# Hand-over of destination scores from PSUM, the setup semaphores, and the opening of the layer-0 edge pass

A Trainium2 kernel in raw Bass, reviewed for correctness before it was run.

## The reference

~~~python
import numpy as np
import jax
import jax.numpy as jnp
def _softmax(x, axis=-1):
    return jax.nn.softmax(x, axis=axis)
def _gelu(x):
    return jax.nn.gelu(x, approximate=True)
def _silu(x):
    return jax.nn.silu(x)
def _sigmoid(x):
    return jax.nn.sigmoid(x)
def _layernorm(x, axis=-1, eps=1e-05):
    m = jnp.mean(x, axis=axis, keepdims=True)
    v = jnp.var(x, axis=axis, keepdims=True)
    return (x - m) / jnp.sqrt(v + eps)
def _scatter_add(tgt, idx, src, axis=0):
    return tgt.at[idx].add(src)
def _segment_sum(src, seg, n):
    return jax.ops.segment_sum(src, seg, n)
kernel_name = 'mk_gnn_resnorm_d2_gnn_r32_fd75a5'
def setup_inputs(seed: int=0):
    np.random.seed(seed)
    _w = jnp.asarray
    def _rec_inputs():
        import jax
        import jax.numpy as jnp
        _gk = jax.random.key(seed)
        x = -0.0003713 + 1 * jax.random.normal(jax.random.fold_in(_gk, 1), (3125, 256), jnp.float32)
        _s = jax.random.randint(jax.random.fold_in(_gk, 2), (25000,), 0, 3125, jnp.int32)
        _d = jax.random.randint(jax.random.fold_in(_gk, 3), (25000,), 0, 3125, jnp.int32)
        _loop = jnp.arange(3125, dtype=jnp.int32)
        src = jnp.concatenate([_s, _d, _loop])
        dst = jnp.concatenate([_d, _s, _loop])
        _o = jnp.argsort(dst, stable=True)
        src = src[_o]
        dst = dst[_o]
        edge_type_200 = jax.random.randint(jax.random.fold_in(_gk, 12), (53125,), 0, 200, jnp.int32)
        return (x, src, dst, edge_type_200)
    x, src, dst, edge_type_200 = _rec_inputs()
    def _L0_gnn_setup():
        import jax, jax.numpy as jnp
        import numpy as np
        N, D, E, R = (50000, 256, 20000, 200)
        if __name__ == '__main__':
            out = reference(**setup_inputs())
            print(out.shape, out.dtype)
        key = jax.random.key(seed)
        ks = jax.random.split(key, 12)
        def xavier(k, shape, gain=np.sqrt(2.0)):
            fan_in, fan_out = (shape[0], shape[1])
            bound = gain * np.sqrt(6.0 / (fan_in + fan_out))
            return jax.random.uniform(k, shape, jnp.float32, -bound, bound)
        return {'h': jax.random.normal(ks[0], (N, D), jnp.float32), 'rel_emb': jax.random.normal(ks[1], (R, D), jnp.float32) * 0.1, 'weight_neighbor': xavier(ks[2], (D, D)), 'a': xavier(ks[3], (3 * D, 1)), 'W3': xavier(ks[4], (3 * D, 3 * D)), 'loop_weight': xavier(ks[5], (D, D)), 'evolve_loop_weight': xavier(ks[6], (D, D)), 'src': jax.random.randint(ks[7], (E,), 0, N, jnp.int32), 'dst': jax.random.randint(ks[8], (E,), 0, N, jnp.int32), 'etype': jax.random.randint(ks[9], (E,), 0, R, jnp.int32)}
    _L0_gnn_all = _L0_gnn_setup()
    _L0_gnn_in = {k: v for k, v in _L0_gnn_all.items() if k in ('rel_emb', 'weight_neighbor', 'a', 'W3', 'loop_weight', 'evolve_loop_weight')}
    del _L0_gnn_all
    def _L1_gnn_setup():
        import jax, jax.numpy as jnp
        import numpy as np
        N = 3125
        E = 50000
        IN_FEATS = 256
        OUT_FEATS = 256
        MAXK = 32
        def _maxk(x, k):
            _, idx = jax.lax.top_k(x, k)
            rows = jnp.arange(x.shape[0])[:, None]
            mask = jnp.zeros_like(x).at[rows, idx].set(1.0)
            return x * mask
        key = jax.random.key(seed)
        k1, k2, k3, k4, k5 = jax.random.split(key, 5)
        feat = jax.random.normal(k1, (N, IN_FEATS), dtype=jnp.float32)
        W_self = jax.random.normal(k2, (IN_FEATS, OUT_FEATS), dtype=jnp.float32) * (1.0 / np.sqrt(IN_FEATS))
        W_neigh = jax.random.normal(k3, (IN_FEATS, OUT_FEATS), dtype=jnp.float32) * (1.0 / np.sqrt(IN_FEATS))
        src = jax.random.randint(k4, (E,), 0, N, dtype=jnp.int64)
        dst = jax.random.randint(k5, (E,), 0, N, dtype=jnp.int64)
        return {'feat': feat, 'W_self': W_self, 'W_neigh': W_neigh, 'src': src, 'dst': dst}
    _L1_gnn_all = _L1_gnn_setup()
    _L1_gnn_in = {k: v for k, v in _L1_gnn_all.items() if k in ('W_self', 'W_neigh')}
    del _L1_gnn_all
    return {'x': x, 'src': src, 'dst': dst, 'edge_type_200': edge_type_200, 'L0_gnn_rel_emb': _L0_gnn_in['rel_emb'], 'L0_gnn_weight_neighbor': _L0_gnn_in['weight_neighbor'], 'L0_gnn_a': _L0_gnn_in['a'], 'L0_gnn_W3': _L0_gnn_in['W3'], 'L0_gnn_loop_weight': _L0_gnn_in['loop_weight'], 'L0_gnn_evolve_loop_weight': _L0_gnn_in['evolve_loop_weight'], 'L1_gnn_W_self': _L1_gnn_in['W_self'], 'L1_gnn_W_neigh': _L1_gnn_in['W_neigh']}
def reference(x, src, dst, edge_type_200, L0_gnn_rel_emb, L0_gnn_weight_neighbor, L0_gnn_a, L0_gnn_W3, L0_gnn_loop_weight, L0_gnn_evolve_loop_weight, L1_gnn_W_self, L1_gnn_W_neigh):
    import jax
    import jax.numpy as jnp
    def _L0_gnn_ref(h, rel_emb, weight_neighbor, a, W3, loop_weight, evolve_loop_weight, src, dst, etype):
        import jax, jax.numpy as jnp
        import numpy as np
        N, D, E, R = (50000, 256, 20000, 200)
        if __name__ == '__main__':
            out = reference(**setup_inputs())
            print(out.shape, out.dtype)
        n, d = h.shape
        e = src.shape[0]
        in_deg = jax.ops.segment_sum(jnp.ones((e,), h.dtype), dst, num_segments=n)
        loop_message = jnp.where((in_deg > 0)[:, None], h @ loop_weight, h @ evolve_loop_weight)
        W = (W3 @ a)[:, 0]
        w_src, w_dst, w_rel = (W[:d], W[d:2 * d], W[2 * d:])
        rel_e = rel_emb[etype]
        score = h[src] @ w_src + h[dst] @ w_dst + rel_e @ w_rel
        alpha = jnp.exp(jax.nn.leaky_relu(score))[:, None]
        alpha = alpha / jnp.sum(alpha, axis=1, keepdims=True)
        msg = (h[src] + rel_e) @ weight_neighbor * alpha
        agg = jax.ops.segment_sum(msg, dst, num_segments=n)
        node_repr = jax.nn.relu(agg) + loop_message
        return node_repr
    def _L1_gnn_ref(feat, W_self, W_neigh, src, dst):
        import jax, jax.numpy as jnp
        import numpy as np
        N = 3125
        E = 50000
        IN_FEATS = 256
        OUT_FEATS = 256
        MAXK = 32
        def _maxk(x, k):
            _, idx = jax.lax.top_k(x, k)
            rows = jnp.arange(x.shape[0])[:, None]
            mask = jnp.zeros_like(x).at[rows, idx].set(1.0)
            return x * mask
        n = feat.shape[0]
        h_self = feat @ W_self
        h_neigh = feat @ W_neigh
        h_sparse = _maxk(h_neigh, MAXK)
        msg = h_sparse[src]
        summed = jax.ops.segment_sum(msg, dst, num_segments=n)
        deg = jax.ops.segment_sum(jnp.ones((src.shape[0],), dtype=feat.dtype), dst, num_segments=n)
        neigh = summed / jnp.maximum(deg, 1.0)[:, None]
        return h_self + neigh
    x = _layernorm(x + _L0_gnn_ref(x, L0_gnn_rel_emb, L0_gnn_weight_neighbor, L0_gnn_a, L0_gnn_W3, L0_gnn_loop_weight, L0_gnn_evolve_loop_weight, src, dst, edge_type_200), axis=-1)
    x = _layernorm(x + _L1_gnn_ref(x, L1_gnn_W_self, L1_gnn_W_neigh, src, dst), axis=-1)
    return x
_drawn_inputs = setup_inputs
def setup_inputs(seed=0):
    import zlib
    import numpy as np
    out = dict(_drawn_inputs(seed))
    spreads = {}
    factors = {}
    for name, (base, spread) in spreads.items():
        noise = np.random.default_rng([zlib.crc32(name.encode()), seed]).standard_normal(out[name].shape)
        drawn = base * np.exp(spread * noise) if base else spread * noise
        out[name] = jnp.asarray(drawn.astype(out[name].dtype))
    for name, factor in factors.items():
        out[name] = (out[name] * factor).astype(out[name].dtype)
    return out
~~~

## The kernel before

This version passed the check below.

Parts that the change does not touch are left out, as marked.

~~~python
from contextlib import ExitStack
import concourse.bass as bass
from concourse import mybir
def gnn_two_layers(nc, x, src, dst, etype, rel_emb, w_neighbor, a, w3, loop_w, evolve_w, w_self, w_neigh, out):
    f32, i32, bf16 = mybir.dt.float32, mybir.dt.int32, mybir.dt.bfloat16
    ALU, ACT, AX = mybir.AluOpType, mybir.ActivationFunctionType, mybir.AxisListType
    RMAX = bass.bass_isa.ReduceOp.max
    P = 128
    N, D = x.shape
    E = src.shape[0]
    R = rel_emb.shape[0]
    KD = D // P
    NT = -(-N // P)
    TAIL = N - (NT - 1) * P
    NPAD = NT * P
    EFULL = E // P
    EREM = E - EFULL * P
    GT = 8
    SLOTS = 4
    NG = -(-(EFULL + 1) // (GT * SLOTS)) * SLOTS
    ITERS = NG // SLOTS
    NE = NG * GT
    LOOK = 2
    RC = 4
    RP = NE // RC
    STAGES = NG + LOOK
    ROW0 = 272
    NACC = N + P
    TOPK = 32
    EPS = 1e-5
    LOWEST = -3.4028234663852886e38
    MAXPASS = NT
    X0 = 4
    score_bank = (0, 1, 2, 4, 5, 6, 0)
    LT = max(NT, 2 * ITERS)
    SC = 512
    table0 = nc.dram_tensor("table0", (NPAD, ROW0), f32).ap()
    table1 = nc.dram_tensor("table1", (NPAD, D), f32).ap()
    ctx = ExitStack()
    with ctx:
        def sb(name, shape, dt=f32):
            return ctx.enter_context(nc.sbuf_tensor(name, shape, dt))
        def sem(name):
            return ctx.enter_context(nc.semaphore(name))
# ... lines 45 to 51 left out
        sums = sb("sums", [P, 4, NACC])
        dst_score = sb("dst_score", [P, NACC])
        rel_score = sb("rel_score", [P, R])
        rows = sb("rows", [P, SLOTS, GT, ROW0])
# ... lines 56 to 131 left out
        ps = [ctx.enter_context(nc.psum_tensor(f"ps{b}", [P, 512], f32)) for b in range(8)]
# ... lines 133 to 143 left out
        s_w3a = sem("s_w3a")
        s_dscore = sem("s_dscore")
        s_dscore_sb = sem("s_dscore_sb")
        s_w = sem("s_w")
        s_w_plus = sem("s_w_plus")
# ... lines 149 to 157 left out
        s_relp = sem("s_relp")
        s_setup = sem("s_setup")
        s_xs = sem("s_xs")
        s_xt = sem("s_xt")
# ... lines 162 to 193 left out
        class Layer:
            def __init__(self, tag):
                self.base = sem(f"base_ready{tag}")
                self.staged = sem(f"staged{tag}")
                self.allowed = sem(f"allowed{tag}")
# ... lines 199 to 210 left out
                self.summed = sem(f"summed{tag}")
                self.added = sem(f"added{tag}")
        L0, L1 = Layer("0"), Layer("1")
        def over_tiles(eng, step, head=4):
# ... lines 215 to 275 left out
        def _(pool):
            for k, pad in enumerate((N, 0, 0)):
                pool.memset(edge_rows[:, k, RC - 1, :], pad).then_inc(s_pads, 1)
            pool.memset(rel_sb, 0.0).then_inc(s_pads, 1)
            pool.memset(x_sb[:, NT - 1:LT, :], 0.0).then_inc(s_pads, 1)
            pool.memset(ident[:], 0.0).then_inc(s_ident, 1)
            pool.iota(iota_i, pattern=[[1, 256]], base=0, channel_multiplier=0).then_inc(s_ones, 1)
            pool.wait_ge(s_ident, 1)
            pool.affine_select(out=ident[:], in_=ident[:], compare_op=ALU.not_equal, fill=1.0, base=0,
                               pattern=[[-1, P]], channel_multiplier=1).then_inc(s_ident, 1)
            pool.memset(dst_score[:, NPAD:NACC], 0.0).then_inc(s_zero, 1)
            pool.memset(sums[:], 0.0).then_inc(s_zero, 1)
            if LT > NT:
                pool.memset(xT[:, :, NPAD:LT * P], 0.0).then_inc(s_zero, 1)
            pool.wait_ge(s_span, 1)
            pool.partition_all_reduce(span[:].rearrange("p a g -> p (a g)"),
# ... lines 292 to 309 left out
            def gather(L, table, width):
                with pool.Fori(0, n_pass) as p:
                    with pool.Fori(0, ITERS) as it:
                        for s in range(SLOTS):
                            g = it * SLOTS + s
                            if L is L0 and s == 2:
                                pool.wait_ge(s_setup, 1)
                            pool.wait_ge(L.staged, p * STAGES + g + 1)
                            pool.wait_ge(L.summed, p * NG + g + 1)
                            pool.sem_inc(L.allowed, 1)
                            for k in range(GT):
                                pool.indirect_dma_start(
# ... lines 322 to 337 left out
            over_tiles(pool, middle)
            pool.wait_ge(s_acc, NT)
            pool.memset(sums[:, 0:KD, :], 0.0).then_inc(s_rezero, 1)
            for f in range(4):
                pool.wait_ge(s_t1[f], 16 * len(range(f, NT, 4)))
            gather(L1, table1, D)
        @block.scalar
        def _(act):
            def first_copy_in(T, u):
                if known(T, lambda t: t == X0):
                    act.wait_ge(s_x[3], 16)
                if known(T, lambda t: t == 2 * X0):
                    act.wait_ge(s_x[1], 16 * ((NT - 1 - 2 * X0) // 2))
                    act.wait_ge(s_x[2], 16)
                free_of(act, s_xt, T)
                nc.scalar.copy(xs[:, u, :], x_sb[:, bass.ds(T, 1), :].rearrange("p t f -> p (t f)")
                               ).then_inc(s_xs, 1)
            def first_transposed(T, u):
                act.wait_ge(s_xt, T + 1)
                free_of(act, s_tab_ps, T)
                free_of(act, s_xT, T)
                nc.scalar.copy(xTs[:, u, :, :].rearrange("p c n -> p (c n)"), ps[6 + u][:, 0:D]).then_inc(s_xTs, 1)
            def first(T, u, before, f, before4):
                if not known(T, lambda t: t + 1 >= NT):
                    first_transposed(T + 1, 1 - u)
                if known(T, lambda t: t == 2 * X0 - 2):
                    first_copy_in(2 * X0, 0)
                if not known(T, lambda t: t + 3 == 2 * X0 or t + 3 >= NT):
                    first_copy_in(T + 3, 1 - u)
            act.wait_ge(s_eps, 1)
            nc.scalar.activation(eps_t[:], ones[:, 0:1], ACT.Identity, scale=EPS)
            act.wait_ge(s_pads, 3)
            for k, e in enumerate((dst, src, etype)):
                whole = (RC - 1) * RP * P
                act.dma_start(edge_rows[:, k, 0:RC - 1, :],
                              e[0:whole].rearrange("(c r i) -> r c i", c=RC - 1, i=P)).then_inc(s_edges, 16)
                more = EFULL - (RC - 1) * RP
                act.dma_start(edge_rows[0:more, k, RC - 1, :],
                              e[whole:EFULL * P].rearrange("(r i) -> r i", i=P)).then_inc(s_edges, 16)
                act.dma_start(edge_rows[more:more + 1, k, RC - 1, 0:EREM],
                              e[EFULL * P:E].rearrange("(r i) -> r i", r=1)).then_inc(s_edges, 16)
            act.wait_ge(s_x[0], 16)
            first_copy_in(0, 0)
            first_copy_in(1, 1)
            first_transposed(0, 0)
            first_copy_in(2, 0)
            over_tiles(act, first, head=2 * X0)
            def stage(L, s, g):
                nc.scalar.copy(idx_slot[s][:], idx_tab[:, bass.ds(g * GT, GT)])
                nc.scalar.copy(tab_slot[:, s, :, :], tabs[:, :, bass.ds(g * GT, GT)]).then_inc(L.staged, 1)
            def stage_first(L, p):
                act.wait_ge(L.base, p + 1)
                for g in range(LOOK):
                    stage(L, g, g)
            act.wait_ge(s_passes, 1)
            n_pass = act.value_load(passes_i[0:1, 0:1], min_val=1, max_val=MAXPASS)
            stage_first(L0, 0)
            act.wait_ge(s_dscore, 1)
            for b in range(3):
                nc.scalar.copy(dst_score[:, b * SC:(b + 1) * SC], ps[score_bank[b]][:, :])
            act.drain()
            act.sem_inc(s_dscore_sb, 1)
            act.wait_ge(s_dscore, 2)
            for b in range(3, 5):
                nc.scalar.copy(dst_score[:, b * SC:(b + 1) * SC], ps[score_bank[b]][:, :])
            act.drain()
            act.sem_inc(s_dscore_sb, 1)
            def loop_in(T):
                nc.scalar.copy(loop_xT, xT[:, :, tile_cols(T)]).then_inc(s_loop_in, 1)
            def loop_out(T):
                act.wait_ge(s_loop_ps, T + 1)
                nc.scalar.copy(x_sb[:, bass.ds(T, 1), :].rearrange("p t f -> p (t f)"), ps[2][:, 0:D])
                nc.scalar.copy(xT[:, :, tile_cols(T)], ps[2][:, D:2 * D].rearrange("p (c n) -> p c n", c=KD))
            def edge_pass(p, messages):
                with act.Fori(0, ITERS) as it:
                    for s in range(SLOTS):
                        g = it * SLOTS + s
                        act.wait_ge(L0.score, p * NG + g + 1)
                        nc.scalar.activation(sc[:, s % 2, 2, :], sc[:, s % 2, 1, :], ACT.Exp).then_inc(L0.alpha, 1)
                        act.wait_ge(L0.summed, p * NG + g + SLOTS - 1)
                        stage(L0, (s + LOOK) % SLOTS, g + LOOK)
                        act.wait_ge(L0.staged, p * STAGES + g + 1)
                        for k in range(GT):
                            nc.scalar.activation(hot_rel[:, s % 2, k, 0:R], iota[:, 0:R], ACT.Abs,
                                                 bias=tab_slot[:, s, 2, k:k + 1])
                        act.drain()
                        nc.scalar.activation(hot_rel[:, s % 2, :, 0:R], hot_rel[:, s % 2, :, 0:R], ACT.Relu,
                                             bias=ones[:, 0:1], scale=-1.0).then_inc(L0.hot_rel, 1)
                        if messages and s % 2 == 0:
                            loop_in(it * 2 + s // 2)
                        act.wait_ge(L0.hot_dst, p * NG + g + 1)
                        nc.scalar.copy(hot_dst_b[:, s % 2, :, :], hot_dst[:, s % 2, :, :]).then_inc(L0.hot_dst_b, 1)
                        if messages and s % 2 == 1:
                            loop_out(it * 2 + s // 2)
                stage_first(L0, p + 1)
            act.wait_ge(s_dscore, 3)
            edge_pass(0, True)
            with act.If(n_pass > 1):
                with act.Fori(1, n_pass) as p:
                    edge_pass(p, False)
            act.end_ifs()
            def copy_sums(T, u):
                free_of(act, s_agg, T)
                nc.scalar.copy(acc_s[:, u, :, :], sums[:, :, tile_cols(T)]).then_inc(s_acc, 1)
            def parts(T, u):
                act.wait_ge(s_mask, T + 1)
                nc.scalar.activation(yb[:, u, 0, :], x_sb[:, bass.ds(T, 1), :].rearrange("p t f -> p (t f)"),
                                     ACT.Identity, scale=has_edges[:, u, 0:1])
                nc.scalar.activation(yb[:, u, 1, :].rearrange("p (c n) -> p c n", c=KD), xT[:, :, tile_cols(T)],
                                     ACT.Identity, scale=has_edges[:, u, 1:2])
                nc.scalar.activation(yb[:, u, 2, :], ps[0 + u][:, 0:D], ACT.Relu).then_inc(s_parts, 1)
            def deviation(T, u):
                act.wait_ge(s_var, T + 1)
                nc.scalar.activation(col[:, u, 0:1], mv[:, u, 1:2], ACT.Sqrt, bias=eps_t[:]).then_inc(s_std, 1)
            def neighbours_out(T, u, f):
                act.wait_ge(s_l1, T + 1)
                if not known(T, lambda t: t < 4):
                    act.wait_ge(s_sparse, T - 3)
                nc.scalar.copy(hn[:, f, :], ps[6 + u][:, D:2 * D]).then_inc(s_hn, 1)
            def residual_out(T, u):
                nc.scalar.copy(x_sb[:, bass.ds(T, 1), :].rearrange("p t f -> p (t f)"), ps[6 + u][:, 0:D]
                               ).then_inc(s_res, 1)
            def middle(T, u, before, f, before4):
                act.wait_ge(s_rstd, T + 1)
                nc.scalar.activation(x1s[:, u, :], yb[:, u, 3, :], ACT.Identity, bias=col[:, u, 2:3],
                                     scale=col[:, u, 1:2]).then_inc(s_x1, 1)
                act.wait_ge(s_x1t, T + 1)
                free_of(act, s_l1, T)
                nc.scalar.copy(x1Ts[:, u, :], ps[4 + u][:, 0:D]).then_inc(s_x1T, 1)
                if not known(T, lambda t: t + 2 >= NT):
                    parts(T + 2, u)
                if not known(T, lambda t: t + 1 >= NT):
                    deviation(T + 1, 1 - u)
                if not known(T, lambda t: t == 0):
                    neighbours_out(T - 1, 1 - u, (f - 1) % 4)
                    residual_out(T - 1, 1 - u)
                if not known(T, lambda t: t + 4 >= NT):
                    copy_sums(T + 4, u)
            nc.scalar.activation(root[:], ones[:, 0:1], ACT.Sqrt)
            act.wait_ge(L0.added, n_pass * (NG + 1) + 1)
            for T in range(2):
                copy_sums(T, T)
            for T in range(2):
                parts(T, T)
                copy_sums(T + 2, T)
            deviation(0, 0)
            stage_first(L1, 0)
            over_tiles(act, middle, head=5)
            neighbours_out(NT - 1, (NT - 1) % 2, (NT - 1) % 4)
            residual_out(NT - 1, (NT - 1) % 2)
            with act.Fori(0, n_pass) as p:
                with act.Fori(0, ITERS) as it:
                    for s in range(SLOTS):
# ... lines 491 to 494 left out
            def copy_last(T, f):
                if not known(T, lambda t: t < 4):
                    act.wait_ge(s_fagg, T - 3)
                nc.scalar.copy(acc_last[:, f, :, :], sums[:, 0:KD, tile_cols(T)]).then_inc(s_facc, 1)
            def write_out(T, u, f, before4):
                act.wait_ge(s_frstd, T + 1)
# ... lines 501 to 504 left out
            def last(T, u, before, f, before4):
# ... lines 506 to 509 left out
                if not known(T, lambda t: t == 0):
                    write_out(T - 1, 1 - u, (f - 1) % 4, before4 - (f == 0))
            act.wait_ge(L1.added, n_pass * (NG + 1) + 1)
            for T in range(3):
                copy_last(T, T)
# ... lines 515 to 517 left out
        def _(pe):
            pe.sem_inc(L0.summed, SLOTS)
            pe.sem_inc(L1.summed, SLOTS)
            def transpose_edges():
                pe.wait_ge(s_edge_f, 1)
# ... lines 523 to 526 left out
                last.then_inc(s_edge_t, 1)
            def transpose_x(T, u):
                pe.wait_ge(s_xs, T + 1)
                free_of(pe, s_xTs, T)
                for c in range(KD):
                    last = nc.tensor.transpose(ps[6 + u][:, c * P:(c + 1) * P], xs[:, u, c * P:(c + 1) * P], ident[:])
                last.then_inc(s_xt, 1)
            def first(T, u, before, f, before4):
                early = not known(T, lambda t: 2 * X0 - 2 <= t < 2 * X0)
                if early and not known(T, lambda t: t + 2 >= NT):
                    transpose_x(T + 2, u)
                pe.wait_ge(s_xTs, T + 1)
                free_of(pe, s_tab_sb, T)
                for c in range(KD):
                    last = nc.tensor.matmul(ps[0 + u][:, 0:D + 1], xTs[:, u, c, :], w_tab[:, c, :],
                                            start=(c == 0), stop=(c == KD - 1))
                last.then_inc(s_tab_ps, 1)
                if known(T, lambda t: t == 5):
                    transpose_edges()
                if not early:
                    transpose_x(T + 2, u)
            pe.wait_ge(s_ident, 2)
            transpose_x(0, 0)
            transpose_x(1, 1)
            pe.wait_ge(s_wn, 16)
            pe.wait_ge(s_wsrc, 1)
            over_tiles(pe, first, head=2 * X0)
            pe.wait_ge(s_xT, NT)
            pe.wait_ge(s_rel, 32)
            for r in range(2):
                for c in range(KD):
                    last = nc.tensor.transpose(ps[7][:, (2 * c + r) * P:(2 * c + r + 1) * P],
                                               rel_sb[:, r, c * P:(c + 1) * P], ident[:])
            last.then_inc(s_relT, 1)
            pe.wait_ge(s_wvec, 1)
            pe.wait_ge(s_tab_sb, NT)
            pe.wait_ge(s_span, 1)
            def dst_scores(blocks):
                for b in blocks:
                    n = min(NPAD, (b + 1) * SC) - b * SC
                    for c in range(KD):
                        last = nc.tensor.matmul(ps[score_bank[b]][:, 0:n], wd_bc[:, c, :],
                                                xT[:, c, b * SC:b * SC + n], start=(c == 0), stop=(c == KD - 1))
                last.then_inc(s_dscore, 1)
            dst_scores(range(3))
            pe.wait_ge(s_relT_sb, 1)
            for c in range(KD):
                nc.tensor.matmul(ps[7][:, 0:R], wr_bc[:, c, :], relT[:, c, 0:R],
                                 start=(c == 0), stop=(c == KD - 1))
            for r in range(2):
                for c in range(KD):
                    last = nc.tensor.matmul(ps[3][:, r * D:(r + 1) * D], relT[:, c, r * P:(r + 1) * P],
                                            w_tab[:, c, 0:D], start=(c == 0), stop=(c == KD - 1))
            last.then_inc(s_relp, 1)
            dst_scores(range(3, 5))
            pe.wait_ge(s_dscore_sb, 1)
            dst_scores(range(5, 7))
            pe.wait_ge(s_setup, 2)
            pe.wait_ge(s_passes, 1)
            n_pass = pe.value_load(passes_i[0:1, 0:1], min_val=1, max_val=MAXPASS)
            def loop_messages(T):
                pe.wait_ge(s_loop_in, T + 1)
                for c in range(KD):
                    last = nc.tensor.matmul(ps[2][:, :], loop_xT[:, c, :], w_loops[:, c, :],
                                            start=(c == 0), stop=(c == KD - 1))
                last.then_inc(s_loop_ps, 1)
            def edge_pass(p, messages):
                with pe.Fori(0, ITERS) as it:
                    for s in range(SLOTS):
                        g = it * SLOTS + s
                        if messages and s % 2 == 1:
                            loop_messages(it * 2 + s // 2)
                        pe.wait_ge(L0.added, p * (NG + 1) + g + 1)
                        pe.wait_ge(L0.hot_dst, p * NG + g + 1)
                        for q in range(KD):
                            for k in range(GT):
                                nc.tensor.matmul(ps[s % 2][:, q * P:(q + 1) * P], rows[:, s, k, q * P:(q + 1) * P],
                                                 hot_dst[:, s % 2, k, :], start=(k == 0), stop=(k == GT - 1))
                        pe.wait_ge(L0.hot_rel, p * NG + g + 1)
                        pe.wait_ge(L0.hot_dst_b, p * NG + g + 1)
                        for r in range(2):
                            for k in range(GT):
                                last = nc.tensor.matmul(ps[s % 2][:, (KD + r) * P:(KD + r + 1) * P],
                                                        hot_rel[:, s % 2, k, r * P:(r + 1) * P],
                                                        hot_dst_b[:, s % 2, k, :], start=(k == 0), stop=(k == GT - 1))
                        last.then_inc(L0.summed, 1)
            pe.wait_ge(s_w_plus, 1)
            edge_pass(0, True)
            with pe.If(n_pass > 1):
                with pe.Fori(1, n_pass) as p:
                    edge_pass(p, False)
            pe.end_ifs()
            def node_products(T, u):
                pe.wait_ge(s_acc, T + 1)
                if not known(T, lambda t: t < 2):
                    pe.wait_ge(s_parts, T - 1)
                for r in range(2):
                    nc.tensor.matmul(ps[0 + u][:, 0:D + 1], acc_s[:, u, KD + r, :], rel_tab[:, r, :],
                                     start=(r == 0), stop=False)
                for c in range(KD):
                    last = nc.tensor.matmul(ps[0 + u][:, c * P:(c + 1) * P], acc_s[:, u, c, :], ident[:],
                                            start=False, stop=(c == KD - 1))
                last.then_inc(s_agg, 1)
            def middle(T, u, before, f, before4):
                pe.wait_ge(s_x1, T + 1)
                free_of(pe, s_x1T, T)
                for c in range(KD):
                    last = nc.tensor.transpose(ps[4 + u][:, c * P:(c + 1) * P], x1s[:, u, c * P:(c + 1) * P], ident[:])
                last.then_inc(s_x1t, 1)
                if not known(T, lambda t: t + 3 >= NT):
                    node_products(T + 3, 1 - u)
                pe.wait_ge(s_x1T, T + 1)
                free_of(pe, s_res, T)
                for c in range(KD):
                    last = nc.tensor.matmul(ps[6 + u][:, :], x1Ts[:, u, c * P:(c + 1) * P], w_l1[:, c, :],
# ... lines 642 to 648 left out
            with pe.Fori(0, n_pass) as p:
                with pe.Fori(0, ITERS) as it:
                    for s in range(SLOTS):
                        g = it * SLOTS + s
                        pe.wait_ge(L1.added, p * (NG + 1) + g + 1)
                        pe.wait_ge(L1.hot_dst, p * NG + g + 1)
                        pe.wait_ge(L1.gathered[s], (p * ITERS + it + 1) * GT * 16)
# ... lines 656 to 670 left out
        def _(dve):
            V = nc.vector
            def settle():
                dve.drain()
            V.memset(ones[:], 1.0).then_inc(s_eps, 1)
            V.memset(tab_out[:], 0.0)
# ... lines 677 to 696 left out
            def edge_spans():
# ... lines 698 to 700 left out
                V.tensor_reduce(span_in[:, 1, :], dst_f[:].rearrange("p (g k) -> p g k", k=GT), AX.X, ALU.max)
                V.tensor_reduce(base_cur[:], dst_f[:].rearrange("p (g k) -> p g k", k=GT), AX.X, ALU.min)
                settle()
                V.tensor_scalar(span_in[:, 0, :], base_cur[:], -1.0, None, ALU.mult).then_inc(s_span, 1)
            def count_passes():
                dve.wait_ge(s_spanned, 1)
                V.tensor_tensor(base_cur[:], span[:, 0, :], span[:, 1, :], ALU.add)
                settle()
                V.reduce_max(flags[:, 0:1], base_cur[:], AX.X)
                settle()
                V.tensor_scalar(flags[:, 1:2], flags[:, 0:1], float(P), None, ALU.is_ge)
                V.tensor_scalar(flags[:, 2:3], flags[:, 0:1], float(P), None, ALU.is_lt)
                settle()
                V.tensor_scalar(passes_i[:], flags[:, 1:2], float(MAXPASS - 1), 1.0, ALU.mult, ALU.add)
                V.tensor_scalar(base0[:], span[:, 0, :], flags[:, 2:3], -1.0, ALU.mult, ALU.mult)
                settle()
                V.sem_inc(s_passes, 1)
            def set_windows(L):
                V.tensor_copy(base_i[:, 1:1 + NG], base_cur[:])
                V.tensor_tensor(tabs[:, 0, 0:NE].rearrange("p (g k) -> p g k", k=GT),
                                dst_f[:].rearrange("p (g k) -> p g k", k=GT),
                                base_cur[:].unsqueeze(2).broadcast_to([P, NG, GT]), ALU.subtract)
                settle()
                dve.sem_inc(L.base, 1)
            def begin_layer(L):
                V.tensor_copy(base_cur[:], base0[:])
                settle()
                set_windows(L)
            def first(T, u, before, f, before4):
                dve.wait_ge(s_xTs, T + 1)
                V.tensor_copy(xT[:, :, tile_cols(T)], xTs[:, u, :, :]).then_inc(s_xT, 1)
                dve.wait_ge(s_tab_ps, T + 1)
                if not known(T, lambda t: t < 4):
                    dve.wait_ge(s_t0[f], before4 * 16)
                V.tensor_copy(tab_out[:, f, 0:D + 1], ps[0 + u][:, 0:D + 1]).then_inc(s_tab_sb, 1)
                if known(T, lambda t: t == 4):
                    edge_floats()
                if known(T, lambda t: t == 6):
                    edge_tables()
                if known(T, lambda t: t == 7):
                    edge_spans()
                if known(T, lambda t: t == NT - 5):
                    count_passes()
                    begin_layer(L0)
            over_tiles(dve, first, head=2 * X0)
            dve.wait_ge(s_w3a, 3)
            V.tensor_reduce(w_vec[:, KD:6], w3_rest[:, :, 0:3 * D // 4], AX.X, ALU.add)
            settle()
            for c in range(KD):
                V.tensor_scalar(wd_bc[:, c, :], ones[:], w_vec[:, 2 + c:3 + c], None, ALU.mult)
                last = V.tensor_scalar(wr_bc[:, c, :], ones[:], w_vec[:, 4 + c:5 + c], None, ALU.mult)
            last.then_inc(s_wvec, 1)
            dve.wait_ge(s_relT, 1)
            V.tensor_copy(relT.rearrange("p c r -> p (c r)"), ps[7][:, :]).then_inc(s_relT_sb, 1)
            dve.wait_ge(s_relp, 1)
            V.tensor_copy(rel_score[:], ps[7][:, 0:R])
            V.memset(rel_tab[:, :, D:D + 1], 1.0)
            V.tensor_copy(rel_tab[:, :, 0:D], ps[3][:, :].rearrange("p (r f) -> p r f", r=2)).then_inc(s_setup, 1)
            dve.wait_ge(s_dscore, 3)
            for b in range(5, 7):
                n = min(NPAD, (b + 1) * SC) - b * SC
                last = V.tensor_copy(dst_score[:, b * SC:b * SC + n], ps[score_bank[b]][:, 0:n])
            last.then_inc(s_setup, 1)
            dve.wait_ge(s_dscore_sb, 2)
            for f in range(4):
                dve.wait_ge(s_t0[f], 16 * len(range(f, NT, 4)))
            dve.wait_ge(s_zero, 2)
            dve.sem_inc(L0.added, 1)
            dve.sem_inc(L1.added, 1)
            n_pass = dve.value_load(passes_i[0:1, 0:1], min_val=1, max_val=MAXPASS)
            def window_before(g):
                return dve.value_load(base_i[0:1, bass.ds(g, 1)], min_val=0, max_val=N)
            def add_window(L, p, g, s, width, base):
                dve.wait_ge(L.added, p * (NG + 1) + g + 1)
                dve.wait_ge(L.summed, p * NG + g + SLOTS)
                win = sums[:, 0:width, bass.ds(base, P)]
                V.tensor_tensor(win, win, ps[(s + 1) % 2][:, 0:width * P].rearrange("p (q n) -> p q n", n=P),
                                ALU.add).then_inc(L.added, 1)
            def end_pass(L, p):
                dve.wait_ge(L.staged, (p + 1) * STAGES)
                V.tensor_scalar(base_cur[:], base_cur[:], float(P), None, ALU.add)
                settle()
                set_windows(L)
            def window_base(g):
                return dve.value_load(base_i[0:1, bass.ds(g + 1, 1)], min_val=0, max_val=N)
            def look_up(base, b, s, k, which):
                if which == "dst":
                    return V.scalar_tensor_tensor(out=products_d[:, k, :], in0=iota[:, 0:P],
                                                  scalar=tab_slot[:, s, 0, k:k + 1],
                                                  in1=dst_score[:, bass.ds(base, P)], op0=ALU.is_equal,
                                                  op1=ALU.mult, accum_out=score_dst[:, b, k:k + 1])
                return V.scalar_tensor_tensor(out=products_r[:, k, :], in0=iota[:, 0:R],
                                              scalar=tab_slot[:, s, 1, k:k + 1], in1=rel_score[:],
                                              op0=ALU.is_equal, op1=ALU.mult, accum_out=score_rel[:, b, k:k + 1])
            with dve.Fori(0, n_pass) as p:
                dve.wait_ge(L0.added, p * (NG + 1) + 1)
                V.memset(ps[1][:, :], 0.0)
                settle()
                base = window_base(0)
                dve.wait_ge(L0.staged, p * STAGES + 1)
                for which in ("dst", "rel"):
                    for k in range(GT):
                        last = look_up(base, 0, 0, k, which)
                last.then_inc(L0.looked_up, 1)
                with dve.Fori(0, ITERS) as it:
                    for s in range(SLOTS):
                        g = it * SLOTS + s
                        b, b1, s1 = s % 2, (s + 1) % 2, (s + 1) % SLOTS
                        base = window_base(g + 1)
                        nth = dve.snap(p * NG + g + 1)
                        looked = dve.snap(p * (NG + 1) + g + 1)
                        dve.wait_ge(L0.staged, p * STAGES + g + 2)
                        dve.wait_ge(L0.looked_up, looked)
                        look_up(base, b1, s1, 0, "dst")
                        V.tensor_tensor(sc[:, b, 0, :], score_dst[:, b, :], score_rel[:, b, :],
                                        ALU.add).then_inc(L0.joined, 1)
                        look_up(base, b1, s1, 1, "dst")
                        dve.wait_ge(L0.gathered[s], (p * ITERS + it + 1) * GT * 16)
                        dve.wait_ge(L0.joined, nth)
                        V.tensor_tensor(sc[:, b, 0, :], sc[:, b, 0, :], rows[:, s, :, D], ALU.add).then_inc(L0.scored, 1)
                        look_up(base, b1, s1, 2, "dst")
                        dve.wait_ge(L0.scored, nth)
                        V.scalar_tensor_tensor(out=sc[:, b, 1, :], in0=sc[:, b, 0, :], scalar=0.01,
                                               in1=sc[:, b, 0, :], op0=ALU.mult, op1=ALU.max).then_inc(L0.score, 1)
                        for k in (3, 4):
                            look_up(base, b1, s1, k, "dst")
                        dve.wait_ge(L0.alpha, nth)
                        V.tensor_scalar(sc[:, b, 3, :], sc[:, b, 2, :], 0.25, None, ALU.mult).then_inc(L0.quarter, 1)
                        look_up(base, b1, s1, 5, "dst")
                        dve.wait_ge(L0.quarter, nth)
                        V.reciprocal(sc[:, b, 4, :], sc[:, b, 3, :]).then_inc(L0.inverse, 1)
                        look_up(base, b1, s1, 6, "dst")
                        dve.wait_ge(L0.inverse, nth)
                        V.tensor_tensor(sc[:, b, 5, :], sc[:, b, 3, :], sc[:, b, 4, :], ALU.mult).then_inc(L0.weight, 1)
                        look_up(base, b1, s1, 7, "dst")
                        dve.wait_ge(L0.summed, p * NG + g + SLOTS - 1)
                        dve.wait_ge(L0.weight, nth)
                        for k in range(GT):
                            last = V.tensor_scalar(hot_dst[:, b, k, :], iota[:, 0:P], tab_slot[:, s, 0, k:k + 1],
                                                   sc[:, b, 5, k:k + 1], ALU.is_equal, ALU.mult)
                        last.then_inc(L0.hot_dst, 1)
                        for k in range(GT):
                            last = look_up(base, b1, s1, k, "rel")
                        last.then_inc(L0.looked_up, 1)
                        add_window(L0, p, g, s, 4, window_before(g))
                last_base = window_before(NG)
                end_pass(L0, p)
                add_window(L0, p, NG, NG, 4, last_base)
            def write_sparse(T, f, before4=None):
                if known(T, lambda t: t >= 4):
                    dve.wait_ge(s_t1[f], T // 4 * 16)
                elif not isinstance(T, int):
                    dve.wait_ge(s_t1[(f - 1) % 4], before4 * 16)
                V.scalar_tensor_tensor(out=sparse[:, f, :], in0=work[:, f, :], scalar=LOWEST, in1=hn[:, f, :],
                                       op0=ALU.is_equal, op1=ALU.mult).then_inc(s_sparse, 1)
            def counts(T, u):
                dve.wait_ge(s_agg, T + 1)
                V.tensor_scalar(has_edges[:, u, 0:1], ps[0 + u][:, D:D + 1], 0.0, None, ALU.is_gt)
                V.tensor_scalar(has_edges[:, u, 1:2], ps[0 + u][:, D:D + 1], 0.0, None, ALU.is_le)
                V.tensor_scalar(degree[:, bass.ds(T, 1)], ps[0 + u][:, D:D + 1], 1.0, None,
# ... lines 861 to 922 left out
            with dve.Fori(0, n_pass) as p:
                dve.wait_ge(L1.added, p * (NG + 1) + 1)
                V.memset(ps[1][:, :], 0.0)
                settle()
# ... lines 927 to 966 left out
_INS = ["x", "src", "dst", "edge_type_200", "L0_gnn_rel_emb", "L0_gnn_weight_neighbor", "L0_gnn_a", "L0_gnn_W3",
        "L0_gnn_loop_weight", "L0_gnn_evolve_loop_weight", "L1_gnn_W_self", "L1_gnn_W_neigh"]
def kernel(**inputs):
# ... lines 970 to 975 left out
    for name in _INS:
        arr = _np.ascontiguousarray(inputs[name])
        arrays[f"in_{name}_dram"] = arr
        args.append(nc.dram_tensor(f"in_{name}_dram", arr.shape, _mybir.dt.from_np(arr.dtype),
                                   kind="ExternalInput").ap())
    args.append(nc.dram_tensor("out_0_dram", tuple(inputs["x"].shape), _mybir.dt.float32,
# ... lines 982 to 986 left out
~~~

## The change

All seven blocks of destination scores are now copied out of PSUM by the scalar engine, in the three groups in which the tensor engine produces them. The vector engine, which used to copy the last two, can go straight on to layer 0 and run its first eight relation look-ups while the scores are still arriving. It waits for the scores only ahead of the PSUM memset and the destination look-ups. The tensor engine now waits on the vector engine's relation tables and on the scalar engine's third hand-over separately.

~~~diff
--- before.py
+++ after.py
@@ -391,18 +391,15 @@
                     stage(L, g, g)
             act.wait_ge(s_passes, 1)
             n_pass = act.value_load(passes_i[0:1, 0:1], min_val=1, max_val=MAXPASS)
             stage_first(L0, 0)
-            act.wait_ge(s_dscore, 1)
-            for b in range(3):
-                nc.scalar.copy(dst_score[:, b * SC:(b + 1) * SC], ps[score_bank[b]][:, :])
-            act.drain()
-            act.sem_inc(s_dscore_sb, 1)
-            act.wait_ge(s_dscore, 2)
-            for b in range(3, 5):
-                nc.scalar.copy(dst_score[:, b * SC:(b + 1) * SC], ps[score_bank[b]][:, :])
-            act.drain()
-            act.sem_inc(s_dscore_sb, 1)
+            for nth, blocks in enumerate((range(3), range(3, 5), range(5, 7))):
+                act.wait_ge(s_dscore, nth + 1)
+                for b in blocks:
+                    n = min(NPAD, (b + 1) * SC) - b * SC
+                    nc.scalar.copy(dst_score[:, b * SC:b * SC + n], ps[score_bank[b]][:, 0:n])
+                act.drain()
+                act.sem_inc(s_dscore_sb, 1)
             def loop_in(T):
                 nc.scalar.copy(loop_xT, xT[:, :, tile_cols(T)]).then_inc(s_loop_in, 1)
             def loop_out(T):
                 act.wait_ge(s_loop_ps, T + 1)
@@ -429,9 +426,8 @@
                         nc.scalar.copy(hot_dst_b[:, s % 2, :, :], hot_dst[:, s % 2, :, :]).then_inc(L0.hot_dst_b, 1)
                         if messages and s % 2 == 1:
                             loop_out(it * 2 + s // 2)
                 stage_first(L0, p + 1)
-            act.wait_ge(s_dscore, 3)
             edge_pass(0, True)
             with act.If(n_pass > 1):
                 with act.Fori(1, n_pass) as p:
                     edge_pass(p, False)
@@ -580,9 +576,10 @@
             last.then_inc(s_relp, 1)
             dst_scores(range(3, 5))
             pe.wait_ge(s_dscore_sb, 1)
             dst_scores(range(5, 7))
-            pe.wait_ge(s_setup, 2)
+            pe.wait_ge(s_setup, 1)
+            pe.wait_ge(s_dscore_sb, 3)
             pe.wait_ge(s_passes, 1)
             n_pass = pe.value_load(passes_i[0:1, 0:1], min_val=1, max_val=MAXPASS)
             def loop_messages(T):
                 pe.wait_ge(s_loop_in, T + 1)
@@ -755,14 +752,8 @@
             dve.wait_ge(s_relp, 1)
             V.tensor_copy(rel_score[:], ps[7][:, 0:R])
             V.memset(rel_tab[:, :, D:D + 1], 1.0)
             V.tensor_copy(rel_tab[:, :, 0:D], ps[3][:, :].rearrange("p (r f) -> p r f", r=2)).then_inc(s_setup, 1)
-            dve.wait_ge(s_dscore, 3)
-            for b in range(5, 7):
-                n = min(NPAD, (b + 1) * SC) - b * SC
-                last = V.tensor_copy(dst_score[:, b * SC:b * SC + n], ps[score_bank[b]][:, 0:n])
-            last.then_inc(s_setup, 1)
-            dve.wait_ge(s_dscore_sb, 2)
             for f in range(4):
                 dve.wait_ge(s_t0[f], 16 * len(range(f, NT, 4)))
             dve.wait_ge(s_zero, 2)
             dve.sem_inc(L0.added, 1)
@@ -792,16 +783,18 @@
                 return V.scalar_tensor_tensor(out=products_r[:, k, :], in0=iota[:, 0:R],
                                               scalar=tab_slot[:, s, 1, k:k + 1], in1=rel_score[:],
                                               op0=ALU.is_equal, op1=ALU.mult, accum_out=score_rel[:, b, k:k + 1])
             with dve.Fori(0, n_pass) as p:
+                settle()
+                base = window_base(0)
+                dve.wait_ge(L0.staged, p * STAGES + 1)
+                for k in range(GT):
+                    look_up(base, 0, 0, k, "rel")
+                dve.wait_ge(s_dscore_sb, 3)
                 dve.wait_ge(L0.added, p * (NG + 1) + 1)
                 V.memset(ps[1][:, :], 0.0)
-                settle()
-                base = window_base(0)
-                dve.wait_ge(L0.staged, p * STAGES + 1)
-                for which in ("dst", "rel"):
-                    for k in range(GT):
-                        last = look_up(base, 0, 0, k, which)
+                for k in range(GT):
+                    last = look_up(base, 0, 0, k, "dst")
                 last.then_inc(L0.looked_up, 1)
                 with dve.Fori(0, ITERS) as it:
                     for s in range(SLOTS):
                         g = it * SLOTS + s
~~~

## The check

The check is the build for the chip, then a run in the instruction-level simulator with its race detector on. The run must end, and the outputs must be finite and agree with the reference within bounds. The ways it can end:

A. it passes
B. a data race: two accesses to the same memory (SBUF, PSUM or DRAM) that nothing orders, a PSUM bank conflict among them
C. a semaphore race: a wait that different increments can meet, or an increment or clear that is not ordered with a wait and can change what the wait sees
D. deadlock or hang: instructions wait on each other for ever, whether the build finds the cycle, the simulator stops, or the run times out
E. NaN or inf turns up in an output or on the way
F. wrong values: finite, but they differ from the reference by more than the check allows
G. a read of memory that was never written or still holds another tile's data, or an access out of bounds
H. the build refuses the kernel: no space, an operand or instruction that the hardware rules do not allow, or a check of the builder such as low-precision accumulation
I. the chip stops the program with an error

## The review, before the run

**Sizes.** N=3125 gives NT=25, NPAD=3200, NACC=3253 and LT=26. E=53125 gives NG=52, ITERS=13 and STAGES=54. Score blocks 0 to 5 are 512 columns wide. Block 6 covers 3072:3200, so `n` is 128. The slices `dst_score[:, b * SC:b * SC + n]` end at 3200, and the pool's memset owns `NPAD:NACC`. Nothing overlaps and no column is left unwritten.

**Bank 0, used twice by the scores.** Block 0 and block 6 share it. PE holds `dst_scores(range(5, 7))` behind `pe.wait_ge(s_dscore_sb, 1)`, which follows the drain after blocks 0 to 2. The next PE write to bank 0 is group 0 of the edge pass. It now follows `pe.wait_ge(s_dscore_sb, 3)`, so the scalar read of block 6 has ended. The same wait covers bank 2 for `loop_messages` and banks 4, 5 and 6 for later phases. Banks 3 and 7 are read by DVE, and `pe.wait_ge(s_setup, 1)` covers them because its increment sits on the last of those reads.

**Bank 1.** The scalar engine reads block 1 from it and DVE then clears it. `dve.wait_ge(s_dscore_sb, 3)` stands before `V.memset(ps[1][:, :], 0.0)`. PE first writes bank 1 at group 1, behind `L0.added >= 2`. Only DVE's `add_window` for group 0 gives that count, and it runs after the memset.

**Missing drain after the memset.** `settle()` moved to the head of the loop, so no drain follows the memset. Its reader is `add_window` of group 0. Before that, DVE waits for `L0.looked_up` at `looked`, which is 1 in the first pass. That increment comes from the last "dst" look-up, issued after the memset on the same in-order engine. The memset has therefore completed. The same wait covers `score_rel` and `score_dst`.

**The early relation look-ups.** They read `rel_score`, which DVE wrote earlier and the moved `settle()` drains. They also read `tab_slot` (`L0.staged >= p*STAGES+1`) and `iota`. They do not touch `dst_score`. The base register is loaded after a drain. In a second pass the drain also precedes the reuse of `score_rel[:, 0, :]`, and the `L0.added` wait still precedes the memset.

**Counts.** `s_dscore` rises to 3 and the scalar loop waits for 1, 2 and 3. `s_dscore_sb` rises to 3, from one engine only, with waits at 1 and 3. `s_setup` now reaches 1, and the visible waits, in the pool's gather and on PE, both ask for 1. `looked_up` still gains one in the prologue and NG in the loop, matching `p*(NG+1)+g+1`.

**Deadlock.** The scalar engine's third wait needs PE's last score group. That group needs `s_dscore_sb >= 1` and DVE work that precedes the layer loop. `stage_first(L0, 0)` comes before the copies, so DVE's `staged` wait is met. No cycle appears.

**xT.** The scalar engine's removed `act.wait_ge(s_dscore, 3)` before `edge_pass` is replaced by the third trip of the new loop. `loop_out` still cannot overwrite `xT` under PE's score matmuls.

**`L0.added` raised earlier.** It no longer implies that the scores are finished. PE, its visible early consumer, has its own wait at 3. DVE waits at 3 before it reads `dst_score`. The waits `s_zero >= 2` and `s_t0` still precede the increment.

**Numerics.** The same fp32 values are copied by another engine, and `Copy` from PSUM to SBUF is legal there. The order of sums is unchanged.

**Least trusted place.** DVE now writes `products_r` and `score_rel` while PE may still be reading `wd_bc` for blocks 5 and 6. Several setup buffers, such as `relT` and `rel_sb`, look like views of larger tensors, and the declarations are not shown. If `wd_bc` lay inside `products_r`, this would be a race. Nothing visible suggests that it does. A hidden wait for `s_setup` at 2 would hang, but none is visible.

Chances: A 0.90, B 0.04, C 0.01, D 0.02, E 0.005, F 0.01, G 0.005, H 0.005, I 0.005.

Forecast: A.

## The result

The version passed the check.

## An earlier try

An earlier version of this change failed with a data race:

~~~text
PsumBankConflict: PSUM bank conflict (core 0): DVE WRITE(ps1) and the earlier Activation READ(ps1) both use PSUM bank 1, partitions 0-31, and nothing orders them: the earlier instruction is Activation instruction #66 and engine DVE is only synchronized with Activation instructions through #60. Two engines may not access one 2048-byte PSUM bank within the same 32-partition quadrant at the same time, reads included and whether or not their bytes overlap (here partitions 0-127 on Activation and 0-127 on DVE): the bank is one single-ported RAM per partition and the hardware does not arbitrate. On trn2 the NEFF runs to completion and NRT reports TRAINIUM_NC_ERROR_TYPE_PSUM_COLLISION (NRT_EXEC_COMPLETED_WITH_ERR, code 1004), a colliding read can return corrupted data and a colliding Activation or DVE write is mostly dropped; measured for every pairing of a PE write, an Activation read or write and a DVE read or write in one block, clean across quadrants and across banks. Order the two with a semaphore wait, or put them on different banks. (neuron-cc's scheduler fences such pairs, in a pass concourse does not run; Tile serializes the accesses to each PSUM bank.)
[cut]
~~~

From that version to this one:

~~~diff
--- before.py
+++ after.py
@@ -778,26 +778,26 @@
                 if which == "dst":
                     return V.scalar_tensor_tensor(out=products_d[:, k, :], in0=iota[:, 0:P],
                                                   scalar=tab_slot[:, s, 0, k:k + 1],
                                                   in1=dst_score[:, bass.ds(base, P)], op0=ALU.is_equal,
                                                   op1=ALU.mult, accum_out=score_dst[:, b, k:k + 1])
                 return V.scalar_tensor_tensor(out=products_r[:, k, :], in0=iota[:, 0:R],
                                               scalar=tab_slot[:, s, 1, k:k + 1], in1=rel_score[:],
                                               op0=ALU.is_equal, op1=ALU.mult, accum_out=score_rel[:, b, k:k + 1])
             with dve.Fori(0, n_pass) as p:
-                dve.wait_ge(L0.added, p * (NG + 1) + 1)
-                V.memset(ps[1][:, :], 0.0)
                 settle()
                 base = window_base(0)
                 dve.wait_ge(L0.staged, p * STAGES + 1)
                 for k in range(GT):
                     look_up(base, 0, 0, k, "rel")
                 dve.wait_ge(s_dscore_sb, 3)
+                dve.wait_ge(L0.added, p * (NG + 1) + 1)
+                V.memset(ps[1][:, :], 0.0)
                 for k in range(GT):
                     last = look_up(base, 0, 0, k, "dst")
                 last.then_inc(L0.looked_up, 1)
                 with dve.Fori(0, ITERS) as it:
                     for s in range(SLOTS):
                         g = it * SLOTS + s
                         b, b1, s1 = s % 2, (s + 1) % 2, (s + 1) % SLOTS
                         base = window_base(g + 1)
                         nth = dve.snap(p * NG + g + 1)
~~~

## Which parts matter

Each of these was run through the same check:

- the change without its part at lines 395 to 404 (from `act.wait_ge(s_dscore, 1)`) of the kernel before: deadlocked ("DeadlockException: Deadlock detected! / simulate(): machine quiescent with 6 timeline(s) still parked — deadlock: /   core 0 I-155: parked on SemWait { wait: SyncWait { sync_type: semaphore, id: 157, ant_name: Some("s_sparse"), wait_mode: sem_ge_imm, wait_value: Some(1), wait_reg: None }, receive_overhead_ns: 0 }")
- the change without its part at lines 584 to 584 (from `pe.wait_ge(s_setup, 2)`) of the kernel before: deadlocked ("DeadlockException: Deadlock detected! / simulate(): machine quiescent with 5 timeline(s) still parked — deadlock: /   core 0 I-155: parked on SemWait { wait: SyncWait { sync_type: semaphore, id: 157, ant_name: Some("s_sparse"), wait_mode: sem_ge_imm, wait_value: Some(1), wait_reg: None }, receive_overhead_ns: 0 }")
- the change without its part at lines 759 to 764 (from `dve.wait_ge(s_dscore, 3)`) of the kernel before: failed with a data race ("PsumBankConflict: PSUM bank conflict (core 0): Activation READ(ps6) and the earlier DVE READ(ps6) both use PSUM bank 6, partitions 0-31, and nothing orders them: the earlier instruction is DVE instruction #89 and engine Activation is only synchronized with DVE instructions through #85. Two engines may not access one 2048-byte PSUM bank within the same 32-partition quadrant at the same time, reads included and whether or not their bytes overlap (here partitions 0-127 on DVE and 0-127 on Activation): the bank is one single-ported RAM per partition and the ")

## Why

**Bank 1, the riskiest place.** `score_bank` puts score block 1 in `ps[1]`. The scalar engine reads that bank, and DVE later clears it with `V.memset(ps[1][:, :], 0.0)`. The old code ordered the two by `dve.wait_ge(s_dscore_sb, 2)` ahead of `dve.sem_inc(L0.added, 1)`. The change drops that wait.

In the first pass, `dve.wait_ge(L0.added, p * (NG + 1) + 1)` asks for 1, which DVE itself has already added. It therefore orders nothing against the scalar engine. The earlier try kept the memset right behind it and failed: "DVE WRITE(ps1) and the earlier Activation READ(ps1) both use PSUM bank 1". This version puts the memset behind `dve.wait_ge(s_dscore_sb, 3)`. The third increment comes after `act.drain()`, so all scalar score reads have ended.

**The memset and its first reader.** `settle()` moved away from it. For group 0, `add_window` asks for `L0.summed >= 4`, and `pe.sem_inc(L0.summed, SLOTS)` grants that at the start, so this wait gives no cover. The cover is `dve.wait_ge(L0.looked_up, looked)`, whose increment sits on the last "dst" look-up, issued after the memset on the same engine. After the memset, PE's next write to bank 1 is in group 1, behind `L0.added >= 2`, which needs group 0's `add_window`.

**One reader per score bank.** Blocks 5 and 6 sit in banks 6 and 0. With the old DVE copies left in, both engines read bank 6, and the run failed with "Activation READ(ps6) and the earlier DVE READ(ps6)". Two unordered reads are enough for a conflict. Removing the DVE copies takes the second reader of these scores away.

**Semaphore totals.** The new scalar loop raises `s_dscore_sb` three times. With the old two-group copies left in, it stops at 2. In code order, the scalar engine does its two increments and goes on to the edge pass. PE comes to `pe.wait_ge(s_dscore_sb, 3)` after its last score group, and DVE comes to `dve.wait_ge(s_dscore_sb, 3)` after its "rel" look-ups. No increment is left for either, and that run deadlocked.

`s_setup` now gets one increment, on the `rel_tab` copy. DVE passes that point and goes on, while a PE left at `pe.wait_ge(s_setup, 2)` waits for a second one that no longer exists. That run deadlocked too. Both messages print only a parked wait on `s_sparse`. Its visible increment is in DVE's `write_sparse`, after the layer-0 loop, so it fits a later victim rather than the cause.

**Score banks before the edge pass.** PE's `pe.wait_ge(s_dscore_sb, 3)` keeps its writes to banks 0 and 2 behind the scalar reads, and `pe.wait_ge(s_setup, 1)` covers DVE's reads of banks 3 and 7. Only the old value 2 was run in place of this pair. PE with `s_setup` alone was not run.

**Scores before use.** The "dst" look-ups read `dst_score` after `s_dscore_sb >= 3`. The early "rel" look-ups read `rel_score`, which the moved `settle()` drains. Leaving out that `settle()` was not run.

**Not settled.** Dropping `act.wait_ge(s_dscore, 3)` before `edge_pass` was not run alone. By reading, the third trip of the new loop waits for the same value. A group holds 1,024 edges at about 17 per node, roughly 60 nodes, so one pass is likely if groups are consecutive sorted edges. The second-pass ordering would then rest on reading.

## On a chip

The Trainium skill's PSUM page says that colliding accesses to one bank and quadrant raise an error on trn2, mostly return wrong reads and mostly drop scalar or vector writes, though a write colliding with a read alone landed intact, so the bank ordering matters there too; no chip run is shown. Its VectorE page says that a same-engine read-after-write with nothing between read stale data when measured, and that a semaphore, one intervening instruction or strict ordering each removed this; the code's `looked_up` wait supplies a semaphore between the memset and `add_window`. Whether the earlier look-ups save time is not shown.

## The review in hindsight

The forecast was right. The deciding step was on bank 1: "The scalar engine reads block 1 from it and DVE then clears it", closed by the `s_dscore_sb` wait standing before the memset. That is exactly the pair on which the earlier try collided.

The "Counts" paragraph also held: "`s_dscore_sb` rises to 3, from one engine only" and "`s_setup` now reaches 1" are the two totals on which the deadlocked runs turned: in one the total fell short of the wait, in the other a wait asked for more than the total. The section on `L0.added` saw that it no longer implies finished scores.

The paragraph on the missing drain found the real cover, `L0.looked_up`, rather than trusting `L0.summed`, which is met from the start. The possible overlap of `products_r` with `wd_bc` was fairly given as the least trusted place, since the declarations are left out; the passing run reported no race there.

One small gap: the review did not say that unordered reads of one bank by two engines already conflict. That is why the DVE copies of blocks 5 and 6 could not stay as they were beside the scalar ones.

## What to carry to other kernels

When copies out of PSUM move from one engine to another, list for each bank every later access by any engine, memsets included, and find the wait that now orders it; a wait that the engine's own increments already meet does not by itself order it against another engine. Remove the old reader in the same change, or order it against the new one, because unordered reads of one bank and quadrant by two engines already conflict. Then recount each semaphore's increments against the highest value any engine waits for: here a producer left at two of three, or a consumer left at two of one, deadlocked.
